# A change to a kernel

A Trainium2 kernel in Tile for eight cores. Each change is traced through the code before it is run; then its result is given, and at the end why.

## The inputs

From the reference program:

~~~python
kernel_name = 'mk_sandwich_d1_jaxref_r4_20619d'
~~~

The reference program's inputs, by name, type and shape, before any split over the cores:

~~~text
L0_attn_hidden_states: bfloat16 [2, 2048, 256]
L0_attn_wq: bfloat16 [256, 1024]
L0_attn_wk: bfloat16 [256, 1024]
L0_attn_wv: bfloat16 [256, 1024]
L0_attn_wo: bfloat16 [1024, 256]
L0_attn_rel_bias: bfloat16 [32, 16]
L0_ffn_gate_w: bfloat16 [8, 256]
L0_ffn_gate_b: bfloat16 [8]
L0_ffn_expert_w: bfloat16 [8, 256, 256]
L0_ffn_expert_b: bfloat16 [8, 256]
~~~

## The kernel

This version passes the check below. Lines that stand in the diff are not repeated here, as marked.

~~~python
import math
import numpy as np
from concourse import bass, mybir
from concourse.kernels.custom_comms.mesh import (
    tile_mesh_allgather_device,
    tile_mesh_alltoall_device,
)
from concourse.masks import make_identity
F32 = mybir.dt.float32
F16 = mybir.dt.float16
BF16 = mybir.dt.bfloat16
I32 = mybir.dt.int32
U32 = mybir.dt.uint32
ACT = mybir.ActivationFunctionType
ALU = mybir.AluOpType
GROUPS = [list(range(8))]
EPS = 1e-5
def input_shard_spec():
    return {}
def _bucket(rel):
    nb = 16
    out = np.where(rel > 0, nb, 0)
    rp = np.abs(rel)
    safe = np.maximum(rp, 1).astype(np.float32)
    large = 8 + (
        np.log(safe / np.float32(8)) / np.float32(math.log(16.0)) * np.float32(8)
    ).astype(np.int32)
    large = np.minimum(large, 15)
    return out + np.where(rp < 8, rp, large)
def _onehot():
    rel = 255 - np.arange(512)
    m = np.zeros((32, 513), np.float32)
    m[_bucket(rel), np.arange(512)] = 1.0
    m[31, 512] = 1.0
    m[15, :] -= 1.0
    return m
def kernel(tc, ins, outs):
    nc = tc.nc
    x = ins["L0_attn_hidden_states"]
    wq, wk, wv, wo = (ins["L0_attn_" + n] for n in ("wq", "wk", "wv", "wo"))
    relb = ins["L0_attn_rel_bias"]
    gate_w, gate_b = ins["L0_ffn_gate_w"], ins["L0_ffn_gate_b"]
    ew, eb = ins["L0_ffn_expert_w"], ins["L0_ffn_expert_b"]
    out = outs[0]
    x_flat = x.rearrange("b s d -> (b s) d")
    out_flat = out.rearrange("b s d -> (b s) d")
    onehot = nc.inline_tensor(_onehot(), name="onehot_c")
    scratch = nc.dram_tensor("bias_scratch", [2, 512], BF16)
    pid = nc.sync.partition_id()
# ... lines 50 to 141 stand in the diff
            nc.tensor.matmul(pb[0:2, :], rbf[:], oh[:, 0:512], start=True, stop=True)
# ... lines 143 to 239 stand in the diff
        recvs = [const.tile([128, 8, 128], BF16, name=f"recv{s}") for s in range(4)]
        def scores(b, qc, kp):
            s = ps_s.tile([128, 2, 512], F32, name="S")
            for j in range(2):
                kt = kp * 2 + j
                for h in range(2):
# ... lines 246 to 260 stand in the diff
                if blocks:
                    lo = j * 256 + (blocks[0] - 2 * qc) * 128
                    w = 128 * len(blocks)
                    c0 = (blocks[0] - kt) * 128 + 128
                    nc.vector.tensor_tensor(
# ... lines 266 to 273 stand in the diff
                    for qb in range(2):
                        V = VR if kt - (2 * qc + qb) >= 2 else VL
                        c = (h * 2 + qb) * 65
                        for half in range(2):
                            r = slice(half * 64, half * 64 + 64)
# ... lines 279 to 296 stand in the diff
            o = work.tile([128, 2, 2, 64], BF16, name="f_o")
            for qb in range(2):
                nc.vector.tensor_tensor(
                    o[:, qb],
                    sm[:, :, qb, 0:64],
# ... lines 302 to 307 stand in the diff
                nc.tensor.transpose(
                    pt[:, qb * 128 : (qb + 1) * 128],
                    o[:, qb].rearrange("p h d -> p (h d)"),
                    identb[:],
                )
            q8 = (qc % 4) * 2
# ... lines 314 to 371 stand in the diff
                nc.tensor.transpose(
# ... lines 373 to 487 stand in the diff
~~~

## The check

Each version is built for the chip and then run in the instruction-level simulator with its race detector on. The run must end, and the outputs must be finite and agree with the reference within bounds. A version can fail by a data race, a semaphore race, a deadlock, NaN or inf, wrong values, a read of memory that it has not written, or a refusal by the build. The simulator fills memory that was never written with NaN and refuses most reads of bytes that still belong to an earlier tile. Tile gives a tile its slot at its first write; tiles of one tag take their slots in the order in which the code first writes them, while other ready work may be reordered; a deadlock over slots is found when the kernel is built.

## Change 1, to the kernel above

~~~diff
--- before.py
+++ after.py
@@ -50,92 +50,110 @@
     from contextlib import ExitStack
     with ExitStack() as st:
         const = st.enter_context(tc.tile_pool(name="const", bufs=1))
-        work = st.enter_context(tc.tile_pool(name="work", bufs=3))
-        ptp = st.enter_context(tc.tile_pool(name="ptp", bufs=6))
-        ps_s = st.enter_context(
-            tc.tile_pool(name="ps_s", bufs=2, space=bass.MemoryType.PSUM)
+        work = st.enter_context(tc.tile_pool(name="work", bufs=2))
+        ptp = st.enter_context(tc.tile_pool(name="ptp", bufs=16))
+        PS = bass.MemoryType.PSUM
+        ps_s = st.enter_context(tc.tile_pool(name="ps_s", bufs=2, space=PS))
+        ps_acc = st.enter_context(tc.tile_pool(name="ps_acc", bufs=1, space=PS))
+        ps_m = st.enter_context(tc.tile_pool(name="ps_m", bufs=2, space=PS))
+        ET = mybir.EngineType
+        st.enter_context(
+            tc.manual_schedule(engines={ET.PE, ET.Activation, ET.DVE, ET.SP})
         )
-        ps_acc = st.enter_context(
-            tc.tile_pool(name="ps_acc", bufs=1, space=bass.MemoryType.PSUM)
-        )
-        ps_m = st.enter_context(
-            tc.tile_pool(name="ps_m", bufs=2, space=bass.MemoryType.PSUM)
-        )
-        xg = {}
-        for b in range(2):
-            for g in range(4):
-                xg[b, g] = const.tile([128, 4, 256], BF16, name=f"x_{b}_{g}")
-        def load_x(eng, b, g):
-            eng.dma_start(
-                out=xg[b, g][:],
-                in_=x[b, g * 512 : (g + 1) * 512, :].rearrange(
-                    "(t p) d -> p t d", p=128
-                ),
+        x_own = const.tile([128, 4, 256], BF16, name="x_own")
+        def load_own(s):
+            nc.sync.dma_start(
+                out=x_own[:, s, :], in_=x_flat[bass.ds(pid * 128 + s * 1024, 128), :]
             )
         w_s = {}
-        load_x(nc.scalar, 0, 0)
-        for n, w in (("k", wk), ("q", wq), ("v", wv)):
+        def load_w(n, w):
             t = const.tile([128, 2, 128], BF16, name="w_" + n)
             nc.sync.dma_start(
                 out=t[:],
                 in_=w[:, bass.ds(pid * 128, 128)].rearrange("(k p) f -> p k f", p=128),
             )
             w_s[n] = t
-        load_x(nc.scalar, 0, 1)
-        load_x(nc.sync, 0, 2)
-        load_x(nc.sync, 0, 3)
-        oh = const.tile([32, 513], F32, name="oh")
-        nc.gpsimd.dma_start(out=oh[:], in_=onehot[:, :])
+        load_own(0)
         rb = const.tile([32, 2], BF16, name="rb")
         nc.sync.dma_start(out=rb[:], in_=relb[:, bass.ds(pid * 2, 2)])
+        load_own(1)
+        load_w("k", wk)
+        load_w("q", wq)
+        load_w("v", wv)
+        load_own(2)
+        load_own(3)
+        oh = const.tile([32, 513], F32, name="oh")
+        nc.scalar.dma_start(out=oh[:], in_=onehot[:, :])
+        eps_t = const.tile([128, 1], F32, name="eps_t")
+        nc.vector.memset(eps_t[:], EPS)
         ident = const.tile([128, 128], F16, name="ident")
         make_identity(nc, ident[:])
+        jflip = const.tile([128, 128], BF16, name="jflip")
+        nc.gpsimd.memset(jflip[:], 0.0)
+        nc.gpsimd.affine_select(
+            out=jflip[:], in_=jflip[:], compare_op=ALU.not_equal, fill=1.0,
+            base=-127, pattern=[[1, 128]], channel_multiplier=1,
+        )
         identb = const.tile([128, 128], BF16, name="identb")
         nc.vector.tensor_copy(identb[:], ident[:])
-        for g in range(4):
-            load_x(nc.sync, 1, g)
+        identf = const.tile([128, 128], F32, name="identf")
+        nc.vector.tensor_copy(identf[:], ident[:])
+        ones_f = const.tile([128, 1], F32, name="ones_f")
+        nc.vector.memset(ones_f[:], 1.0)
+        eb_s = const.tile([128, 8 * 256], BF16, name="eb_s")
+        row0 = const.tile([128, 128], BF16, name="row0")
         wo_s = const.tile([128, 8, 256], BF16, name="wo_s")
-        nc.sync.dma_start(out=wo_s[:], in_=wo.rearrange("(r p) d -> p r d", p=128))
         ew_s = const.tile([128, 8, 2, 256], BF16, name="ew_s")
-        nc.sync.dma_start(
-            out=ew_s[:], in_=ew.rearrange("e (h p) d -> p e h d", p=128)
-        )
         gw_s = const.tile([8, 256], BF16, name="gw_s")
-        nc.sync.dma_start(out=gw_s[:], in_=gate_w[:, :])
         gb_s = const.tile([128, 8], BF16, name="gb_s")
-        nc.sync.dma_start(out=gb_s[:], in_=gate_b[None, :].to_broadcast([128, 8]))
-        eb_s = const.tile([128, 8 * 256], BF16, name="eb_s")
-        nc.gpsimd.memset(eb_s[:], 0.0)
-        nc.sync.dma_start(out=eb_s[0:1, :], in_=eb.rearrange("e o -> (e o)")[None, :])
-        row0 = const.tile([128, 128], BF16, name="row0")
-        nc.gpsimd.memset(row0[:], 0.0)
-        nc.gpsimd.memset(row0[0:1, :], 1.0)
-        x_own = const.tile([128, 4, 256], BF16, name="x_own")
-        for s in range(4):
+        def late_loads():
+            nc.sync.dma_start(out=wo_s[:], in_=wo.rearrange("(r p) d -> p r d", p=128))
             nc.sync.dma_start(
-                out=x_own[:, s, :], in_=x_flat[bass.ds(pid * 128 + s * 1024, 128), :]
-            )
-        def rsqrt(dst, var, n, tag):
-            v = work.tile([128, n], F32, name="rs_v" + tag)
-            h = work.tile([128, n], F32, name="rs_h" + tag)
-            t = work.tile([128, n], F32, name="rs_t" + tag)
+                out=ew_s[:], in_=ew.rearrange("e (h p) d -> p e h d", p=128)
+            )
+            nc.sync.dma_start(out=gw_s[:], in_=gate_w[:, :])
+            nc.sync.dma_start(out=gb_s[:], in_=gate_b[None, :].to_broadcast([128, 8]))
+            nc.gpsimd.memset(eb_s[:], 0.0)
+            nc.sync.dma_start(
+                out=eb_s[0:1, :], in_=eb.rearrange("e o -> (e o)")[None, :]
+            )
+            nc.gpsimd.memset(row0[:], 0.0)
+            nc.gpsimd.memset(row0[0:1, :], 1.0)
+        def rsqrt_act(dst, var):
+            sd = work.tile([128, 1], F32, name="rs_sd")
+            nc.scalar.activation(sd[:], var, ACT.Sqrt, bias=eps_t[:])
+            nc.vector.reciprocal(dst, sd[:])
+        def rsqrt_seed(dst, var):
+            v = work.tile([128, 1], F32, name="rs_v")
+            h = work.tile([128, 1], F32, name="rs_h")
             nc.vector.tensor_scalar(v[:], var, EPS, None, ALU.add)
+            nc.vector.tensor_scalar(
+                dst.bitcast(I32), v[:].bitcast(I32), -0.5, float(0x5F3759DF), ALU.mult, ALU.add
+            )
             nc.vector.tensor_scalar(h[:], v[:], -0.5, None, ALU.mult)
+            return h
+        def rsqrt_newton(dst, h):
+            t = work.tile([128, 1], F32, name="rs_t")
+            for _ in range(3):
+                nc.vector.scalar_tensor_tensor(
+                    t[:], dst, h[:, 0:1], dst, ALU.mult, ALU.mult
+                )
+                nc.vector.scalar_tensor_tensor(dst, t[:], 1.5, dst, ALU.add, ALU.mult)
+        def ln_stats(src, tag):
+            stt = work.tile([128, 6], F32, name="l_st" + tag)
+            mv = work.tile([128, 2], F32, name="l_mv" + tag)
+            rs = work.tile([128, 1], F32, name="l_rs" + tag)
+            nc.vector.bn_stats(stt[:], src)
+            nc.vector.bn_aggr(mv[:], stt[:])
+            return mv, rs
+        def ln_apply(dst, src, mv, rs):
             nc.vector.tensor_scalar(
-                t[:].bitcast(I32), v[:].bitcast(I32), 1, None, ALU.arith_shift_right
-            )
-            nc.vector.tensor_scalar(
-                dst.bitcast(I32), t[:].bitcast(I32), -1.0, float(0x5F3759DF), ALU.mult, ALU.add
-            )
-            for _ in range(3):
-                nc.vector.tensor_tensor(t[:], dst, dst, ALU.mult)
-                nc.vector.tensor_tensor(t[:], t[:], h[:], ALU.mult)
-                nc.vector.scalar_tensor_tensor(
-                    dst, t[:], 1.5, dst, ALU.add, ALU.mult
-                )
+                dst, src, mv[:, 0:1], rs[:], ALU.subtract, ALU.mult
+            )
         c_far = const.tile([128, 2], F32, name="c_far")
         et = const.tile([128, 2, 384], BF16, name="et")
-        def bias_table():
+        hk = const.tile([128, 2, 384], BF16, name="hk")
+        def bias_table_a():
             rbf = const.tile([32, 2], F32, name="rbf")
             nc.vector.tensor_copy(rbf[:], rb[:])
             pb = ps_m.tile([128, 512], F32, name="misc")
@@ -143,97 +161,88 @@
             eb2 = const.tile([2, 512], BF16, name="eb2")
             nc.scalar.activation(eb2[:], pb[0:2, :], ACT.Exp)
             nc.sync.dma_start(out=scratch[:, :], in_=eb2[:])
-            hk = const.tile([128, 2, 384], BF16, name="hk")
             for h in range(2):
                 base = scratch[h, 0:384]
                 ap = bass.AP(tensor=base.tensor, offset=base.offset, ap=[[1, 128], [1, 384]])
                 nc.sync.dma_start(out=hk[:, h, :], in_=ap)
+            rbr = const.tile([32, 2, 128], F32, name="rbr")
+            for h in range(2):
+                nc.vector.tensor_copy(
+                    rbr[:, h, :], rbf[:, h : h + 1].to_broadcast([32, 128])
+                )
             pc = ps_m.tile([128, 512], F32, name="misc")
-            rbr = const.tile([32, 2, 128], F32, name="rbr")
-            nc.vector.memset(rbr[:], 1.0)
-            nc.vector.tensor_scalar(rbr[:, 0, :], rbr[:, 0, :], rbf[:, 0:1], None, ALU.mult)
-            nc.vector.tensor_scalar(rbr[:, 1, :], rbr[:, 1, :], rbf[:, 1:2], None, ALU.mult)
             for h in range(2):
                 nc.tensor.matmul(
                     pc[:, h : h + 1], rbr[:, h, :], oh[:, 512:513], start=True, stop=True
                 )
             nc.scalar.activation(c_far[:], pc[:, 0:2], ACT.Exp)
+        def bias_table_b():
             for h in range(2):
                 pf = ps_m.tile([128, 512], F32, name="misc")
                 nc.tensor.matmul(pf[:, 0:384], jflip[:], hk[:, h, :], start=True, stop=True)
                 nc.vector.tensor_copy(et[:, h, :], pf[:, 0:384])
-        jflip = const.tile([128, 128], BF16, name="jflip")
-        nc.gpsimd.memset(jflip[:], 0.0)
-        nc.gpsimd.affine_select(
-            out=jflip[:],
-            in_=jflip[:],
-            compare_op=ALU.not_equal,
-            fill=1.0,
-            base=-127,
-            pattern=[[1, 128]],
-            channel_multiplier=1,
-        )
+        xs = [const.tile([128, 2, 128], F16, name=f"xs{s}") for s in range(4)]
+        xall = [const.tile([128, 8, 256], F16, name=f"xall{s}") for s in range(4)]
+        stats = {}
+        def tok_stats(s):
+            mv, rs = ln_stats(x_own[:, s, :], f"x{s}")
+            stats[s] = mv, rs
+        def tok_rs(s):
+            mv, rs = stats[s]
+            rsqrt_act(rs[:], mv[:, 1:2])
+        def tok_send(s):
+            mv, rs = stats[s]
+            xn = work.tile([128, 256], F16, name="p_xn")
+            ln_apply(xn[:], x_own[:, s, :], mv, rs)
+            pt = ps_m.tile([128, 2, 128], F16, name="misc")
+            for k in range(2):
+                nc.tensor.transpose(pt[:, k, :], xn[:, k * 128 : (k + 1) * 128], ident[:])
+            nc.vector.tensor_copy(xs[s][:], pt[:])
+            tile_mesh_allgather_device(
+                tc, xall[s][:], xs[s][:].rearrange("p k t -> p (k t)"),
+                "R P F -> S P R F", replica_groups=GROUPS,
+            )
         KT, QT, VL, VR = {}, {}, {}, {}
         for b in range(2):
-            for g in range(4):
-                KT[b, g] = const.tile([128, 512], F16, name=f"kt_{b}_{g}")
-                QT[b, g] = const.tile([128, 512], F16, name=f"qt_{b}_{g}")
-                VL[b, g] = const.tile([128, 4, 2, 65], BF16, name=f"vl_{b}_{g}")
-                VR[b, g] = const.tile([128, 4, 2, 65], BF16, name=f"vr_{b}_{g}")
-        def copy(eng, o, i):
+            KT[b] = const.tile([128, 2048], F16, name=f"kt_{b}")
+            QT[b] = const.tile([128, 2048], F16, name=f"qt_{b}")
+            VL[b] = const.tile([128, 16, 2, 65], BF16, name=f"vl_{b}")
+            VR[b] = const.tile([128, 16, 2, 65], BF16, name=f"vr_{b}")
+            nc.gpsimd.memset(VL[b][:, :, :, 64:65], 1.0)
+        def xslice(s, j):
+            return xall[s][:, 2 * j : 2 * j + 2, :].rearrange(
+                "p r (k t) -> p r k t", k=2
+            )
+        def proj(n, s, j, eng=None):
+            b, o = s // 2, (s % 2) * 1024 + j * 256
+            dst = (KT if n == "k" else QT)[b][:, o : o + 256]
+            pp = ps_m.tile([128, 256], F32, name="misc")
+            for k in range(2):
+                nc.tensor.matmul(
+                    pp[:], w_s[n][:, k, :], xslice(s, j)[:, :, k, :],
+                    start=k == 0, stop=k == 1,
+                )
             if eng is nc.scalar:
-                nc.scalar.copy(o, i)
+                nc.scalar.copy(dst, pp[:])
             else:
-                nc.vector.tensor_copy(o, i)
-        def prep(b, g, eng):
-            xt = xg[b, g]
-            stt = work.tile([128, 4, 6], F32, name="p_st")
-            mv = work.tile([128, 4, 2], F32, name="p_mv")
-            rs = work.tile([128, 4], F32, name="p_rs")
-            for t in range(4):
-                nc.vector.bn_stats(stt[:, t, :], xt[:, t, :])
-                nc.vector.bn_aggr(mv[:, t, :], stt[:, t, :])
-            rsqrt(rs[:], mv[:, :, 1], 4, "p")
-            xn = work.tile([128, 4, 256], F16, name="p_xn")
-            for t in range(4):
-                nc.vector.tensor_scalar(
-                    xn[:, t, :], xt[:, t, :], mv[:, t, 0:1], rs[:, t : t + 1],
-                    ALU.subtract, ALU.mult,
-                )
-            xT = work.tile([128, 2, 512], F16, name="p_xT", bufs=2)
-            for k in range(2):
-                pt = ps_m.tile([128, 512], F16, name="misc")
-                for t in range(4):
-                    nc.tensor.transpose(
-                        pt[:, t * 128 : (t + 1) * 128],
-                        xn[:, t, k * 128 : (k + 1) * 128],
-                        ident[:],
-                    )
-                copy(eng, xT[:, k, :], pt[:])
-            for n, dst in (("k", KT[b, g]), ("q", QT[b, g])):
-                pp = ps_m.tile([128, 512], F32, name="misc")
+                nc.vector.tensor_copy(dst, pp[:])
+        def proj_v(s, j):
+            b, t0 = s // 2, (s % 2) * 8 + j * 2
+            pv = ps_m.tile([128, 2, 128], F32, name="misc")
+            for t in range(2):
                 for k in range(2):
                     nc.tensor.matmul(
-                        pp[:], w_s[n][:, k, :], xT[:, k, :], start=k == 0, stop=k == 1
+                        pv[:, t, :], xslice(s, j)[:, t, k, :], w_s["v"][:, k, :],
+                        start=k == 0, stop=k == 1,
                     )
-                copy(eng, dst[:], pp[:])
-            pv = ps_m.tile([128, 512], F32, name="misc")
-            for t in range(4):
-                for k in range(2):
-                    nc.tensor.matmul(
-                        pv[:, t * 128 : (t + 1) * 128],
-                        xT[:, k, t * 128 : (t + 1) * 128],
-                        w_s["v"][:, k, :],
-                        start=k == 0,
-                        stop=k == 1,
-                    )
-            pv4 = pv[:].rearrange("p (t h d) -> p t h d", t=4, h=2)
-            nc.vector.memset(VL[b, g][:, :, :, 64:65], 1.0)
-            nc.vector.tensor_copy(VL[b, g][:, :, :, 0:64], pv4)
+            nc.vector.tensor_copy(
+                VL[b][:, t0 : t0 + 2, :, 0:64],
+                pv[:].rearrange("p t (h d) -> p t h d", h=2),
+            )
             for h in range(2):
                 nc.gpsimd.tensor_scalar(
-                    VR[b, g][:, :, h, :], VL[b, g][:, :, h, :], c_far[:, h : h + 1], 0.0,
-                    ALU.mult, ALU.add,
+                    VR[b][:, t0 : t0 + 2, h, :], VL[b][:, t0 : t0 + 2, h, :],
+                    c_far[:, h : h + 1], 0.0, ALU.mult, ALU.add,
                 )
         rall = const.tile([128, 64], F32, name="rall")
         sends = [const.tile([128, 8, 128], BF16, name=f"send{s}") for s in range(4)]
@@ -246,15 +255,16 @@
                     r = slice(h * 64, h * 64 + 64)
                     nc.tensor.matmul(
                         s[:, h, j * 256 : (j + 1) * 256],
-                        KT[b, kt // 4][r, (kt % 4) * 128 : (kt % 4 + 1) * 128],
-                        QT[b, qc // 2][r, (qc % 2) * 256 : (qc % 2 + 1) * 256],
-                        start=True,
-                        stop=True,
+                        KT[b][r, kt * 128 : (kt + 1) * 128],
+                        QT[b][r, qc * 256 : (qc + 1) * 256],
+                        start=True, stop=True,
                     )
             return s
-        def expo(s, qc, kp):
+        def expo(s):
             p = ptp.tile([128, 2, 512], BF16, name="P")
             nc.scalar.activation(p[:], s[:], ACT.Exp)
+            return p
+        def band(qc, kp, p):
             for j in range(2):
                 kt = kp * 2 + j
                 blocks = [q for q in (2 * qc, 2 * qc + 1) if abs(q - kt) <= 1]
@@ -266,8 +276,7 @@
                         p[:, :, lo : lo + w], p[:, :, lo : lo + w], et[:, :, c0 : c0 + w],
                         ALU.mult,
                     )
-            return p
-        def av(b, qc, kp, p, accs):
+        def av(b, qc, kp, p, accs, first, last):
             for j in range(2):
                 kt = kp * 2 + j
                 for h in range(2):
@@ -279,18 +288,19 @@
                             nc.tensor.matmul(
                                 accs[half][:, c : c + 65],
                                 p[r, h, j * 256 + qb * 128 : j * 256 + (qb + 1) * 128],
-                                V[b, kt // 4][r, kt % 4, h, :],
-                                start=kp == 0 and j == 0 and h == 0 and qb == 0,
-                                stop=kp == 7 and j == 1,
+                                V[b][r, kt, h, :],
+                                start=first and j == 0 and h == 0 and qb == 0,
+                                stop=last and j == 1,
                                 skip_group_check=True,
                             )
-        def finish_chunk(b, qc, accs):
+        def finish(b, qc, accs):
             tmp = work.tile([128, 260], F32, name="f_tmp")
             nc.vector.tensor_copy(tmp[:], accs[0][:, 0:260])
             sm = work.tile([128, 2, 2, 65], F32, name="f_sum")
             nc.vector.tensor_tensor(
                 sm[:].rearrange("p h q d -> p (h q d)"), tmp[:], accs[1][:, 0:260], ALU.add
             )
+            yield
             i = (b * 8 + qc) * 4
             r = rall[:, i : i + 4]
             nc.vector.reciprocal(r, sm[:, :, :, 64].rearrange("p h q -> p (h q)"))
@@ -302,6 +312,7 @@
                     r.rearrange("p (h q) -> p h q", h=2)[:, :, qb][:, :, None].to_broadcast([128, 2, 64]),
                     ALU.mult,
                 )
+            yield
             s = b * 2 + qc // 4
             pt = ps_m.tile([128, 256], BF16, name="misc")
             for qb in range(2):
@@ -314,58 +325,75 @@
             nc.vector.tensor_copy(
                 sends[s][:, q8 : q8 + 2, :].rearrange("p r t -> p (r t)"), pt[:]
             )
+            if qc % 4 == 3:
+                tile_mesh_alltoall_device(
+                    tc, recvs[s][:], sends[s][:], replica_groups=GROUPS
+                )
         x1 = const.tile([128, 4, 256], F32, name="x1")
         x2T = const.tile([128, 4, 2, 128], BF16, name="x2T")
-        psums = [const.tile([128, 2, 2], F32, name=f"psums{b}") for b in range(2)]
+        psums = const.tile([128, 4, 2], F32, name="psums")
         pall = [const.tile([128, 8, 2], F32, name=f"pall{b}") for b in range(2)]
         pmine = [const.tile([128, 2], F32, name=f"pmine{b}") for b in range(2)]
-        def layer_norm_stats(src, tag):
-            stt = work.tile([128, 6], F32, name="l_st" + tag)
-            mv = work.tile([128, 2], F32, name="l_mv" + tag)
-            rs = work.tile([128, 1], F32, name="l_rs" + tag)
-            nc.vector.bn_stats(stt[:], src)
-            nc.vector.bn_aggr(mv[:], stt[:])
-            rsqrt(rs[:], mv[:, 1:2], 1, "l")
-            return mv, rs
-        def post(s):
+        def post(s, tail):
             b = s // 2
             po = ps_m.tile([128, 256], F32, name="misc")
             for r in range(8):
                 nc.tensor.matmul(
                     po[:], recvs[s][:, r, :], wo_s[:, r, :], start=r == 0, stop=r == 7
                 )
-            mv, rs = layer_norm_stats(po[:], "a")
+                if r % 2 == 1:
+                    yield
             y = work.tile([128, 256], F32, name="po_y")
-            nc.vector.tensor_scalar(
-                y[:], po[:], mv[:, 0:1], rs[:], ALU.subtract, ALU.mult
-            )
+            def rsq(mv, rs):
+                if tail:
+                    rsqrt_act(rs[:], mv[:, 1:2])
+                    return
+                h = rsqrt_seed(rs[:], mv[:, 1:2])
+                yield
+                rsqrt_newton(rs[:], h)
+                yield
+            mv, rs = ln_stats(po[:], "a")
+            yield
+            yield from rsq(mv, rs)
+            ln_apply(y[:], po[:], mv, rs)
             nc.vector.tensor_tensor(x1[:, s, :], y[:], x_own[:, s, :], ALU.add)
-            mv, rs = layer_norm_stats(x1[:, s, :], "b")
+            yield
+            mv, rs = ln_stats(x1[:, s, :], "b")
+            yield
+            yield from rsq(mv, rs)
             xn = work.tile([128, 256], F32, name="po_xn")
-            nc.vector.tensor_scalar(
-                xn[:], x1[:, s, :], mv[:, 0:1], rs[:], ALU.subtract, ALU.mult
-            )
+            ln_apply(xn[:], x1[:, s, :], mv, rs)
+            yield
+            pq = ps_m.tile([128, 2], F32, name="misc")
+            for k in range(2):
+                nc.tensor.matmul(
+                    pq[:, k : k + 1], xn[:, k * 128 : (k + 1) * 128], ones_f[:],
+                    start=True, stop=True,
+                )
+            if s % 2 == 0:
+                nc.vector.tensor_copy(psums[:, s, :], pq[:])
+            else:
+                nc.vector.tensor_tensor(pmine[b][:], pq[:], psums[:, s - 1, :], ALU.add)
+                tile_mesh_allgather_device(
+                    tc, pall[b][:], pmine[b][:], "R P F -> S P R F", replica_groups=GROUPS
+                )
+            yield
             pt = ps_m.tile([128, 2, 128], F32, name="misc")
             for k in range(2):
                 nc.tensor.transpose(pt[:, k, :], xn[:, k * 128 : (k + 1) * 128], identf[:])
-            nc.vector.tensor_reduce(
-                psums[b][:, s % 2, :], pt[:], mybir.AxisListType.X, ALU.add
-            )
             nc.vector.tensor_copy(x2T[:, s, :, :], pt[:])
-        identf = const.tile([128, 128], F32, name="identf")
-        nc.vector.tensor_copy(identf[:], ident[:])
         ewT = const.tile([128, 2, 8 * 256], BF16, name="ewT")
         gwT = const.tile([128, 2, 8], F32, name="gwT")
         def expert_prep(e):
+            pt = ps_m.tile([128, 2, 256], BF16, name="misc")
             for k in range(2):
-                pt = ps_m.tile([128, 256], BF16, name="misc")
                 for h in range(2):
                     nc.tensor.transpose(
-                        pt[:, h * 128 : (h + 1) * 128],
+                        pt[:, k, h * 128 : (h + 1) * 128],
                         ew_s[:, e, h, k * 128 : (k + 1) * 128],
                         identb[:],
                     )
-                nc.vector.tensor_copy(ewT[:, k, e * 256 : (e + 1) * 256], pt[:])
+            nc.vector.tensor_copy(ewT[:, :, e * 256 : (e + 1) * 256], pt[:])
         def gate_prep():
             pt = ps_m.tile([128, 2, 8], BF16, name="misc")
             for k in range(2):
@@ -373,115 +401,227 @@
                     pt[:, k, :], gw_s[:, k * 128 : (k + 1) * 128], identb[0:8, 0:8]
                 )
             nc.vector.tensor_scalar(gwT[:], pt[:], 1.0 / 2048, None, ALU.mult)
-        gates = {}
+        gates, dgap = {}, {}
         def gating(b):
-            nc.vector.tensor_tensor(
-                pmine[b][:], psums[b][:, 0, :], psums[b][:, 1, :], ALU.add
-            )
-            tile_mesh_allgather_device(
-                tc, pall[b][:], pmine[b][:], "R P F -> S P R F", replica_groups=GROUPS
-            )
             ps = work.tile([128, 2], F32, name="g_ps")
             nc.vector.tensor_reduce(
                 ps[:], pall[b][:].rearrange("p r k -> p k r"), mybir.AxisListType.X, ALU.add
             )
+            yield
             pl = ps_m.tile([128, 8], F32, name="misc")
             for k in range(2):
                 nc.tensor.matmul(
                     pl[:], ps[:, k : k + 1].to_broadcast([128, 128]), gwT[:, k, :],
                     start=k == 0, stop=k == 1,
                 )
+            yield
             lg = work.tile([128, 8], F32, name="g_lg")
             nc.vector.tensor_tensor(lg[:], pl[:], gb_s[:], ALU.add)
             top = const.tile([128, 8], F32, name=f"g_top{b}")
             idx = const.tile([128, 8], U32, name=f"g_idx{b}")
             nc.vector.max(top[:], lg[:])
             nc.vector.max_index(idx[:], top[:], lg[:])
-            d = work.tile([128, 1], F32, name="g_d")
+            d = const.tile([128, 1], F32, name=f"g_d{b}")
             nc.vector.tensor_tensor(d[:], top[:, 0:1], top[:, 1:2], ALU.subtract)
+            dgap[b] = d, idx
+        def gate_values(b):
+            d, idx = dgap[b]
             th = work.tile([128, 1], F32, name="g_th")
             nc.scalar.activation(th[:], d[:], ACT.Tanh, scale=0.5)
             g = const.tile([128, 2], F32, name=f"g_{b}")
             nc.vector.tensor_scalar(g[:, 0:1], th[:], 0.5, 0.5, ALU.mult, ALU.add)
             nc.vector.tensor_scalar(g[:, 1:2], th[:], -0.5, 0.5, ALU.mult, ALU.add)
-            gates[b] = (g, idx)
-        fin = [const.tile([128, 2, 256], BF16, name=f"fin{b}") for b in range(2)]
-        fall = [const.tile([128, 8, 512], BF16, name=f"fall{b}") for b in range(2)]
-        def ffn(b):
-            g, idx = gates[b]
-            es = [
+            gates[b] = g
+        fin = [const.tile([128, 256], BF16, name=f"fin{s}") for s in range(4)]
+        fall = [const.tile([128, 8, 256], BF16, name=f"fall{s}") for s in range(4)]
+        experts = {}
+        def ffn_experts(b):
+            idx = dgap[b][1]
+            experts[b] = [
                 nc.tensor.value_load(idx[0:1, i : i + 1], min_val=0, max_val=7)
                 for i in range(2)
             ]
-            for i in range(2):
-                s = b * 2 + i
-                ph = ps_m.tile([128, 2, 256], F32, name="misc")
-                for j in range(2):
-                    sl = bass.ds(es[j] * 256, 256)
-                    for k in range(2):
-                        nc.tensor.matmul(
-                            ph[:, j, :], x2T[:, s, k, :], ewT[:, k, sl],
-                            start=k == 0, stop=False,
-                        )
+        ges = {}
+        def ffn_mm(s):
+            ph = ps_s.tile([128, 2, 256], F32, name="S")
+            for j in range(2):
+                sl = bass.ds(experts[s // 2][j] * 256, 256)
+                for k in range(2):
                     nc.tensor.matmul(
-                        ph[:, j, :], row0[:], eb_s[:, sl], start=False, stop=True
+                        ph[:, j, :], x2T[:, s, k, :], ewT[:, k, sl], start=k == 0, stop=False
                     )
-                ge = work.tile([128, 2, 256], F32, name="ge")
-                nc.scalar.activation(ge[:], ph[:], ACT.Gelu)
-                y0 = work.tile([128, 256], F32, name="y0")
-                nc.vector.tensor_scalar(y0[:], ge[:, 0, :], g[:, 0:1], None, ALU.mult)
-                nc.vector.scalar_tensor_tensor(
-                    y0[:], ge[:, 1, :], g[:, 1:2], y0[:], ALU.mult, ALU.add
-                )
-                mv, rs = layer_norm_stats(y0[:], "c")
-                nc.vector.tensor_scalar(
-                    y0[:], y0[:], mv[:, 0:1], rs[:], ALU.subtract, ALU.mult
-                )
-                nc.vector.tensor_tensor(fin[b][:, i, :], y0[:], x1[:, s, :], ALU.add)
+                nc.tensor.matmul(ph[:, j, :], row0[:], eb_s[:, sl], start=False, stop=True)
+            ge = work.tile([128, 2, 256], F32, name="ge")
+            nc.scalar.activation(ge[:], ph[:], ACT.Gelu)
+            ges[s] = ge
+        ys = {}
+        def ffn_mix(s):
+            g, ge = gates[s // 2], ges[s]
+            y0 = work.tile([128, 256], F32, name="y0")
+            nc.vector.tensor_scalar(y0[:], ge[:, 0, :], g[:, 0:1], None, ALU.mult)
+            nc.vector.scalar_tensor_tensor(
+                y0[:], ge[:, 1, :], g[:, 1:2], y0[:], ALU.mult, ALU.add
+            )
+            mv, rs = ln_stats(y0[:], "c")
+            rsqrt_act(rs[:], mv[:, 1:2])
+            ys[s] = y0, mv, rs
+        def ffn_out(s):
+            y0, mv, rs = ys[s]
+            ln_apply(y0[:], y0[:], mv, rs)
+            nc.vector.tensor_tensor(fin[s][:], y0[:], x1[:, s, :], ALU.add)
+        def ffn_gather(s):
             tile_mesh_allgather_device(
-                tc,
-                fall[b][:],
-                fin[b][:].rearrange("p i d -> p (i d)"),
-                "R P F -> S P R F",
-                replica_groups=GROUPS,
-            )
-            for i in range(2):
-                s = b * 2 + i
-                nc.sync.dma_start(
-                    out=out_flat[s * 1024 : (s + 1) * 1024, :].rearrange(
-                        "(r p) d -> p r d", p=128
-                    ),
-                    in_=fall[b][:, :, i * 256 : (i + 1) * 256],
-                )
-        bias_table()
-        for g in range(4):
-            prep(0, g, nc.scalar)
-        gate_prep()
-        background = [lambda g=g: prep(1, g, nc.vector) for g in range(4)]
-        background += [lambda e=e: expert_prep(e) for e in range(8)]
-        steps = [(s // 2, (s % 2) * 4 + q, kp) for s in range(4) for q in range(4) for kp in range(8)]
+                tc, fall[s][:], fin[s][:], "R P F -> S P R F", replica_groups=GROUPS
+            )
+            nc.sync.dma_start(
+                out=out_flat[s * 1024 : (s + 1) * 1024, :].rearrange(
+                    "(r p) d -> p r d", p=128
+                ),
+                in_=fall[s][:],
+            )
+        dummy = const.tile([128, 1], F32, name="dummy")
+        def preload(func):
+            nc.scalar.activation(dummy[:], ones_f[:], func)
+        tok_stats(0)
+        tok_rs(0)
+        tok_send(0)
+        tok_stats(1)
+        tok_rs(1)
+        tok_send(1)
+        tok_stats(2)
+        tok_stats(3)
+        tok_rs(2)
+        tok_rs(3)
+        bias_table_a()
+        tok_send(2)
+        tok_send(3)
+        late_loads()
+        pieces = {
+            -1: [("k", 0, 0, nc.scalar), ("q", 0, 0)],
+            0: [("k", 0, 1)], 1: [("k", 0, 2)], 2: [("k", 0, 3)], 3: [("q", 0, 1)],
+            7: [("k", 1, 0)], 8: [("k", 1, 1)], 9: [("k", 1, 2)], 10: [("k", 1, 3)],
+            14: [("q", 0, 2)], 20: [("q", 0, 3)],
+            26: [("q", 1, 0)], 28: [("q", 1, 1)], 30: [("q", 1, 2)], 31: [("q", 1, 3)],
+        }
+        after = {
+            3: [bias_table_b],
+            4: [lambda: proj_v(0, 0)], 5: [lambda: proj_v(0, 1)],
+            6: [lambda: proj_v(0, 2)], 7: [lambda: proj_v(0, 3)],
+            11: [lambda: proj_v(1, 0)], 12: [lambda: proj_v(1, 1)],
+            13: [lambda: proj_v(1, 2)], 14: [lambda: proj_v(1, 3)],
+        }
+        fill = [gate_prep]
+        for s in (2, 3):
+            for j in range(4):
+                fill.append(lambda s=s, j=j: proj("k", s, j))
+        fill.append(lambda: proj("q", 2, 0))
+        for s in (2, 3):
+            for j in range(4):
+                fill.append(lambda s=s, j=j: proj_v(s, j))
+        for s in (2, 3):
+            for j in range(4):
+                if (s, j) != (2, 0):
+                    fill.append(lambda s=s, j=j: proj("q", s, j))
+        fill += [lambda e=e: expert_prep(e) for e in range(8)]
+        order = [(0, q, k) for h in range(2) for q in range(2) for k in range(4 * h, 4 * h + 4)]
+        order += [(0, q, k) for q in range(2, 8) for k in range(8)]
+        order += [(1, q, k) for q in range(8) for k in range(8)]
+        av_order = [(b, q, k) for b in range(2) for q in range(8) for k in range(8)]
+        where = {o: i for i, o in enumerate(order)}
+        LAG = 2
+        P = {}
+        bg, bands = [], []
+        na = 0
         accs = None
-        n = 0
-        for b, qc, kp in steps:
+        def chunk_done(b, qc, accs):
+            yield from finish(b, qc, accs)
+            if qc % 4 == 3:
+                s = b * 2 + qc // 4
+                if s == 3:
+                    return
+                for _ in range(5):
+                    yield
+                yield from post(s, False)
+                if s == 1:
+                    for _ in range(5):
+                        yield
+                    yield from gating(0)
+                    yield
+                    gate_values(0)
+        def do_av():
+            nonlocal na, accs
+            b, qc, kp = av_order[na]
             if kp == 0:
                 accs = [ps_acc.tile([128, 512], F32, name=f"acc{i}") for i in range(2)]
-            s = scores(b, qc, kp)
-            p = expo(s, qc, kp)
-            av(b, qc, kp, p, accs)
-            n += 1
-            if n % 4 == 0 and background and n >= 8:
-                background.pop(0)()
+            av(b, qc, kp, P.pop((b, qc, kp)), accs, kp == 0, kp == 7)
+            na += 1
             if kp == 7:
-                finish_chunk(b, qc, accs)
-                if qc % 4 == 3:
-                    sc = b * 2 + qc // 4
-                    tile_mesh_alltoall_device(
-                        tc, recvs[sc][:], sends[sc][:], replica_groups=GROUPS
-                    )
-                    post(sc)
-                    if sc == 1:
-                        gating(0)
-                    if sc == 3:
-                        ffn(0)
-                        gating(1)
-                        ffn(1)
+                g = chunk_done(b, qc, accs)
+                next(g, None)
+                return g
+            return None
+        N = len(order)
+        for a in pieces[-1]:
+            proj(*a)
+        S = {0: scores(*order[0])}
+        for i in range(N):
+            for a in pieces.get(i, ()):
+                proj(*a)
+            if i + 1 < N:
+                S[i + 1] = scores(*order[i + 1])
+            new = []
+            if i >= 5:
+                for _ in range(2):
+                    if na < N and where[av_order[na]] <= i - (LAG if i >= 20 else 5):
+                        g = do_av()
+                        if g:
+                            new.append(g)
+                            break
+            b, qc, kp = order[i]
+            P[order[i]] = p = expo(S.pop(i))
+            for f in after.get(i, ()):
+                f()
+            bands.append((qc, kp, p))
+            while i >= 3 and bands:
+                band(*bands.pop(0))
+            busy = len(bg)
+            bg = [g for g in bg if next(g, StopIteration) is not StopIteration]
+            bg += new
+            if i >= 16 and fill and (busy < 2):
+                fill.pop(0)()
+        preload(ACT.Gelu)
+        while na < N:
+            g = do_av()
+        for f in fill:
+            f()
+        for _ in bg:
+            for _ in _:
+                pass
+        for _ in g:
+            pass
+        ffn_experts(0)
+        ffn_mm(0)
+        ffn_mm(1)
+        preload(ACT.Sqrt)
+        ffn_mix(0)
+        for _ in post(3, True):
+            pass
+        preload(ACT.Gelu)
+        ffn_out(0)
+        for _ in gating(1):
+            pass
+        gate_values(1)
+        ffn_experts(1)
+        ffn_mm(2)
+        ffn_mm(3)
+        preload(ACT.Sqrt)
+        ffn_mix(1)
+        ffn_out(1)
+        ffn_gather(0)
+        ffn_gather(1)
+        ffn_mix(2)
+        ffn_out(2)
+        ffn_gather(2)
+        ffn_mix(3)
+        ffn_out(3)
+        ffn_gather(3)
~~~

### Trace

1. The diff, hunk by hunk.
- Pools: `work` 3→2 bufs, `ptp` 6→16, and `manual_schedule` over PE, Activation, DVE and SP.
- Loads: the `xg` tiles go. Each core loads `x_own`; `late_loads` takes the later weights.
- Norm helpers: `rsqrt_act`, `rsqrt_seed`, `rsqrt_newton`, `ln_stats`, `ln_apply`.
- Bias table is split in a and b; `hk` moves out.
- `xs`, `xall`, `tok_*` and an allgather of normalised x replace `prep`. `KT`, `QT`, `VL`, `VR` become one tile per batch.
- `scores`, `av`, `band`: new indices and flags. `finish` and `post` become generators; `psums` comes from a ones matmul.
- FFN: per-s `fin` and `fall`; `ph` moves to tag `S`.
- Driver: `order`, `av_order`, `pieces`, `after`, `fill`, `bg`, and a reordered tail.

2. PSUM space. `S` is 4096 B, two banks, times 2 = 4. `acc0` and `acc1` take 2 and `misc` 2. That is 8 banks of 8. `ph` is `[128, 2, 256]` F32, 2048 B, inside an `S` slot.

3. SBUF space. The large const tiles are `xall` 16384, `KT`+`QT` 16384, `VL`+`VR` 16640, `sends`+`recvs` 16384, `fall` 16384, `ew_s`+`ewT` 16384, `wo_s`+`eb_s` 8192 and `x1` 4096. With the rest the const pool is near 130 KB. `ptp` adds 32768 and `work` about 17 KB. About 180 KB stands against some 208 KiB, so there is room.

4. Does the gathered x have the right layout? Rank r loads rows `pid * 128 + s * 1024`, transposes both halves into `xs[s]` as (k t), and `xall[s]` gets rank r at index r. Hence `xall[s][:, r, k*128+t]` is feature k·128+p of token s·1024+r·128+t. `proj("k", 0, 1)` reads r = 2, 3 and writes columns 256 to 511, tokens 256 to 511. For s=3, j=3 the column is 1024+768=1792 of `KT[1]`. The rhs is `[128, 2, 128]`, 256 columns, as many as `pp`. `proj_v(3, 3)` has t0 = 14 and fills tiles 14 and 15.

5. Are K and Q written before `scores` reads them? Before i=0: K cols 0–255, Q cols 0–255, `scores(0,0,0)`. At i=0, `("k",0,1)` precedes `scores(0,0,1)`. At i=3, `("q",0,1)` precedes `(0,1,0)`. At i=7, `("k",1,0)` precedes `order[8] = (0,0,4)`, whose kt 8, 9 read cols 1024–1279. Q for qc=2 comes at i=14 and is needed at i=15. For qc=3: i=20 against 23. For qc=4: i=26 against 31.
Batch 1 is first scored at i=63. Its eight K pieces and `q(2,0)` are among the first ten entries of `fill`, popped from i=16. `busy` reaches 2 only when a short `finish` overlaps a `post`, so they are out well before 63. All 33 entries fit in the loop, and the remainder is run after it anyway.

6. Are V, `P` and the band ready for `av`? At i=5, `where=0 <= 0`, so kp 0 runs and reads kt 0, 1 from `proj_v(0, 0)` at `after[4]`. At i=8 kp 3 runs, after `after[7]`. At i=9, `av_order[4]` has where 8 and waits until i=13; its V comes at 11. Kp 7 runs at i=16, V at 14. `bias_table_b` is at 3, before the first `band`. `P` 8 is banded at i=8. From i=20 the lag is 2 and the band is applied in its own iteration, so no `P` reaches `av` unbanded.

7. Can `ptp` run out? Before `expo` of i=16, `av` has consumed 0–3 and 8–11. Tile 16 finds a slot even in strict rotation. Tile 20 follows the reads of `P` 4 and 5 at i=17. Afterwards few are live. `S`: `scores(i+1)` needs the slot of i-1, and `expo(i-1)` is ahead of it in the code.

8. Accumulators. `accs` has one buffer each. At kp 7, `next(g, None)` runs `finish` to its first `yield`, past both reads, before the next `accs` is written. In `av`, `start=first and j==0 and h==0 and qb==0` clears the bank once per chunk; later groups find clear bits and overwrite, as the Trainium skill's PSUM page describes. The two halves write separate banks, so row tiles do not meet in one.

9. Does `post` starve `misc`? `po` is held over yields while `proj`, `finish` and `expert_prep` take `misc`. One slot remains, and each of these tiles is written and read in one piece. A second holder would be `pl` in `gating`, or another `po`. The generator of s=1 starts near i=66 and needs about 28 steps, ending near 94; `post(2)` begins past 97. `gating(0)` follows its own `post`. Two holders never meet. Slots come from a free pool, so a held slot does not block the other.

10. Arithmetic of the new norms. The seed is int(v)·(-0.5)+0x5F3759DF; fp32 rounding of the integers costs some tens of low units, and three Newton steps remove that. `t = dst*h*dst` with h=-0.5v, then (t+1.5)·dst, is right. `rsqrt_act` is 1/sqrt(var+EPS). The sqrt error measured on the ScalarE page is far under a bf16 step.

11. `pq`: lhsT is `xn` [tokens, 128 features], rhs ones, giving feature sums over 128 tokens. The second `start=True` clears bits of the finished column, not its data. Even s stores, odd s adds `psums[:, s - 1, :]`. Gates scale by 1/2048, which is 8 cores × 256 tokens. `pmine` is gathered before `gating` reads `pall`.

12. FFN slots. `ge` has 2 bufs, and `ffn_mm(0)`, `ffn_mm(1)` fill both. `ffn_mix(0)` frees one for `ges[2]`. `ffn_mm(3)` then needs the slot of `ges[1]`, whose readers in `ffn_mix(1)` stand later in the code. Is that a cycle? The Activation engine waits at Gelu for s=3. The reads of `ges[1]` are the first two DVE instructions of `ffn_mix(1)`, needing `gates[0]`, `ges[1]` and a free `y0`. `ffn_out(0)` is earlier on DVE, and the DVE work of `gating(1)` and `gate_values(1)` needs from the Activation engine only work ahead of the Gelu, such as the Tanh. The Sqrt of `ffn_mix(1)` comes after those reads. So DVE proceeds and releases the slot. This holds if each engine's order is kept separately. Whether `manual_schedule` does so is in no printed line, though an order per named engine is what its argument suggests.
PE is free too: `ph` 2 and 3 reuse `S` slots released by Gelu 0 and 1.

13. Remaining accesses. `y0`, `l_mvc`, `l_rsc` are live for one s at a time. `eb_s` is zeroed before row 0 is loaded. `c_far` is written in `bias_table_a` before any `VR`. `VL` column 64 is set before the GpSimd multiply, which has no PSUM operand. PSUM outputs of 2-byte type are all transposes of even length. `ln_apply` and `psums` give DVE one PSUM tensor each. At the end `na` lacks two steps, so `g` is the last chunk's generator, and draining it issues the alltoall before `post(3, True)`. The mesh helpers' bodies are not shown; there are now 14 calls instead of 8.

14. Weighing. Every traced index, slot and dependency closes. The riskiest new access is the Gelu write of `ges[3]` into the slot of `ges[1]`, closed by the first two DVE reads in `ffn_mix(1)`, which depend on nothing behind that Gelu. What is left is a build deadlock if the manual order were global. The forecast is a pass.

Verdict before the run: it passes the check (chance of passing: 71 in 100).

### Result

The version passed the check.

## Why change 1 passed

A near version read memory that it had not written, or went out of bounds:

~~~text
concourse.bass_interp.WorkerFailure: Worker process crashed during simulation: 1 (exit code 1), 2 (exit code 1), 3 (exit code 1), 4 (exit code 1), 6 (exit code 1), 7 (exit code 1), 8 (exit code 1)
Worker 1 raised RuntimeError: Attempt to read data for sbuf tensor et_156 (id: 25) accessed memory that's uninitialized
(The other workers' errors are in this exception's `raised`, and on stderr.)
~~~

From that version to this one:

~~~diff
--- before.py
+++ after.py
@@ -531,5 +531,5 @@
         LAG = 2
         P = {}
-        bg = []
+        bg, bands = [], []
         na = 0
         accs = None
@@ -573,5 +573,5 @@
             if i >= 5:
                 for _ in range(2):
-                    if na < N and where[av_order[na]] <= i - LAG:
+                    if na < N and where[av_order[na]] <= i - (LAG if i >= 20 else 5):
                         g = do_av()
                         if g:
@@ -580,7 +580,9 @@
             b, qc, kp = order[i]
             P[order[i]] = p = expo(S.pop(i))
-            band(qc, kp, p)
             for f in after.get(i, ()):
                 f()
+            bands.append((qc, kp, p))
+            while i >= 3 and bands:
+                band(*bands.pop(0))
             busy = len(bg)
             bg = [g for g in bg if next(g, StopIteration) is not StopIteration]
~~~

The rule comes from the near version's message: a DVE read of SBUF that nothing wrote stops the run. Tile draws a dependency on a write already traced, so `bias_table_b` must stand before the first `band` in the code.

It is traced in `after[3]`. The near version called `band(qc, kp, p)` directly after `expo` at i=0. There qc=0, kp=0 gives kt=0 and blocks 0 and 1, so `band` reads `et[:, :, c0 : c0 + w]`, three iterations before `nc.vector.tensor_copy(et[:, h, :], pf[:, 0:384])`. The message names `et_156`.

Here the `after` functions run first. `bands.append((qc, kp, p))` holds the tiles of i=0 to 3 until `while i >= 3 and bands`, behind the table.

Delaying the band would not suffice alone. With lag 2, i=5 would take av steps 0 and 1, since 1 <= 3. Step 1 reads V tiles 2 and 3, which `proj_v(0, 1)` writes only in `after[5]`, later in that iteration; the message does not show this one, and it was not run alone. `(LAG if i >= 20 else 5)` moves step 1 to i=6. With either lag `av` stays behind the delayed bands: tile 0 is banded at i=3 and, by `if i >= 5`, consumed at i=5.

On a chip. No chip run of this version is shown, and a pass in the simulator leaves that open.

The trace in hindsight. Step 6 decides it: it sets `bias_table_b` at 3 before the first `band`, V of kt 0 and 1 at `after[4]` before i=5, and step 4 of `av_order` at i=13 with V at 11. Recounted: 33 `fill` entries, 14 mesh calls against 8, two `av` steps left after the loop, 28 yields in the generator of s=1.

Step 12 rested on a guess about `manual_schedule`, and step 13 left the mesh helpers' bodies unseen. The pass settles both for build and simulator: no slot cycle through `ges[3]`, and no race reported in the gathers. Step 14 names `ges[3]` as the riskiest access; the near version failed on the order that step 6 closes.

To carry over. When a software pipeline traces table or projection writes inside its loop, list for the first iterations where each write stands in the code against the first read of those bytes, including the order of calls within one iteration.
